# A change to a kernel

A Trainium2 kernel in raw Bass. Each change is traced through the code before it is run; then its result is given, and at the end why.

## The inputs

From the reference program:

~~~python
kernel_name = 'mk_early_fusion_d1_tok_img768_r4_2cabc1'
~~~

The reference program's inputs, by name, type and shape:

~~~text
x: float32 [8, 3, 96, 96]
txt: float32 [8, 512, 192]
L0_tok_W: float32 [192, 768]
L0_tok_b: float32 [192]
L0_attn_Wq: float32 [192, 192]
L0_attn_Wk: float32 [192, 192]
L0_attn_Wv: float32 [192, 192]
L0_attn_Wo: float32 [192, 192]
L0_attn_gammas: float32 [3]
L0_attn_gn_weight: float32 [192]
L0_attn_gn_bias: float32 [192]
L0_ffn_router_w: float32 [16, 192]
L0_ffn_w1: float32 [192, 3072]
L0_ffn_w2: float32 [3072, 192]
~~~

## The kernel

This version passes the check below. Parts that the changes do not touch are left out, as marked.

~~~python
import math
from contextlib import ExitStack
import concourse.bass as bass
from concourse import mybir
F32 = mybir.dt.float32
F32R = mybir.dt.float32r
ALU = mybir.AluOpType
ACT = mybir.ActivationFunctionType
AX = mybir.AxisListType
P = 128
B = 8
D = 192
IMG = 36
TXT = 512
L = IMG + TXT
NT = -(-L // P)
LAST = L - (NT - 1) * P
HALF = L // 2
H = 3
HD = D // H
KT = 6
# ... lines 22 to 24 left out
KEY_LAST = SUMS + NT - 1
LX = (NT - 1) * P + KEY_LAST
WIDTH = [LX - I * P for I in range(NT)]
OFF = [sum(WIDTH[:I]) for I in range(NT)]
PW = sum(WIDTH)
E = 16
EW = [128] * 8 + [256] * 8
TILE_E = [e for e in range(E) for _ in range(EW[e] // P)]
NW = len(TILE_E)
LAST_OF = [max(k for k in range(NW) if TILE_E[k] == e) for e in range(E)]
TOPK = 8
W1_SHARE = NW * P // B
W2_PART = 3
W2_PARTS = NW // W2_PART
TOKENS = B * L
# ... lines 40 to 42 left out
FROM = [sum(WIDTHS[:t]) for t in range(NTT)]
SEG = 4
U_BANK = 3
QK_W, V_W, O_W, R_W = 3 * P, D, D, E
AW = QK_W + V_W + O_W + R_W
DECAY_L = 127 + L + 1
# ... lines 49 to 56 left out
X_BANKS = (1, 6)
QK_BANKS = (4, 1, 6)
SCORE_BANKS = [(0, 7), (3, 2), (0, 6)]
V_BANKS = ((7, NT - 1, 1), (3, 0, 2), (4, 2, 2))
PT_BANKS = [(4, 1, 0, 6), (6, 0, 3, 5), (3, 4, 5, 2)]
# ... lines 62 to 67 stand in the diff
LAST_WO = (4, 5, 2)
LAST_GN = {6: 4, 7: 3}
LAST_O = (4, 3, 2)
Y_ROWS = (P, HD)
ATTEND_TILES = ((0, 3, 4), (1, 2))
ATTEND_W = (2 * P + LAST, 2 * P)
ATTEND_AT = {0: 0, 3: P, 4: 2 * P, 1: ATTEND_W[0], 2: ATTEND_W[0] + P}
PT_AT = {4: 0, 2: L, 3: L + 3 * P, 1: L + 7 * P, 0: L + 9 * P}
def score_at(hh, I):
    two_banks, third = SCORE_BANKS[hh]
    if I in (2, 3):
        return 512 * third + (I - 2) * (L - 2 * P)
# ... lines 80 to 86 stand in the diff
        return scope.enter_context(nc.sbuf_tensor(name, shape, dt))
    def sem(name):
        return ctx.enter_context(nc.semaphore(name))
    with ctx:
        def overlay(first, later):
            made = []
            for group in (first, later):
                scope = ExitStack()
                made.append([sb(name, shape, dt, scope) for name, shape, dt in group])
# ... lines 96 to 99 left out
            size = [sum(4 * math.prod(shape[1:]) for _, shape, _ in group) for group in (first, later)]
# ... lines 101 to 103 left out
        (h,), (res0, res1, res2, *gate) = overlay(
            [("h", [P, B, NT, D], F32)],
            [(f"res{i}", [P, SEG, D], F32) for i in range(3)] + [(f"gate{i}", [P, TW], F32) for i in range(4)])
        res = [res0, res1, res2]
        ident = sb("ident", [P, P])
        ct = sb("ct", [E, TW])
        ps = ctx.enter_context(nc.psum_tensor("ps", [P, 8, 512], F32))
        psf = ps[:, :, :].rearrange("p b n -> p (b n)")
        def sg(name, shape, dt=F32):
            return sb(name, shape, dt, staging)
        aw_raw = sg("aw_raw", [P, 2, AW])
        pat, tokw = sg("pat", [P, KT, B * IMG]), sg("tokw", [P, KT, D])
        tokb = sg("tokb", [P, 2])
        emb = sg("emb", [P, 2, B * IMG])
        gam = sg("gam", [P, H])
        drow = sg("drow", [P, H, DECAY_L])
# ... lines 120 to 138 left out
        v = sb("v", [P, NT, D])
        pt = sb("pt", [P, L + 10 * P])
# ... lines 141 to 143 left out
        (ot0, ot1), (out_a, out_r) = overlay([("ot0", [P, 2, L], F32), ("ot1", [P, 2, L], F32)],
                                             [("out_a", [P, TW], F32), ("out_r", [P, TW], F32)])
        ot = [ot0, ot1]
        out_t = sb("out_t", [P, SEG, HD])
        aw_hi, aw_lo = sb("aw_hi", [P, 2, AW], F32R), sb("aw_lo", [P, 2, AW], F32R)
# ... lines 149 to 153 left out
        y = sb("y", [P, 3, L], F32R)
# ... lines 155 to 172 left out
        top, left = sb("top", [P, SEG, TOPK]), sb("left", [P, SEG, E])
        chosen, tsum, tinv, comb = sb("chosen", [P, SEG, E]), sb("tsum", [P, SEG]), sb("tinv", [P, SEG]), sb("comb", [P, SEG, E])
        decay_rows = nc.dram_tensor("decay_rows", [H, P * DECAY_L], F32).ap()
# ... lines 176 to 182 stand in the diff
        aw_hi_ready, aw_lo_ready = sem("aw_hi_ready"), sem("aw_lo_ready")
        emb_done, emb_copied, embt_done, embt_copied = sem("emb_done"), sem("emb_copied"), sem("embt_done"), sem("embt_copied")
        ln1_var, ln1_rstd, xn_ready = sem("ln1_var"), sem("ln1_rstd"), sem("xn_ready")
        ln2_rstd, ln2_normed = sem("ln2_rstd"), sem("ln2_normed")
        xt_done, xt_ext, xt_hi, xt_lo = sem("xt_done"), sem("xt_ext"), sem("xt_hi"), sem("xt_lo")
        qk_done, qk_hi, qk_lo = sem("qk_done"), sem("qk_hi"), sem("qk_lo")
        v_done, v_copied = sem("v_done"), sem("v_copied")
        s_done, decayed, nm_ready = sem("s_done"), sem("decayed"), sem("nm_ready")
        exp_done, probs_ready = sem("exp_done"), sem("probs_ready")
        pt_done, pt_copied = sem("pt_done"), sem("pt_copied")
        o_done, o_copied = sem("o_done"), sem("o_copied")
        gn_part, gn_sum, gn_var = sem("gn_part"), sem("gn_sum"), sem("gn_var")
        y_coeff, y_hi, y_lo = sem("y_coeff"), sem("y_hi"), sem("y_lo")
        wo_done, wo_added, ln2_var, xn2_ready = sem("wo_done"), sem("wo_added"), sem("ln2_var"), sem("xn2_ready")
        first_normed = sem("first_normed")
        x2t_done, x2_hi, x2_lo = sem("x2t_done"), sem("x2_hi"), sem("x2_lo")
        lg_done, l_sub, l_exp = sem("lg_done"), sem("l_sub"), sem("l_exp")
        comb_ready, ct_done, ct_copied, ct_stored = sem("comb_ready"), sem("ct_done"), sem("ct_copied"), sem("ct_stored")
        tick = {n: sem(f"tick_{n}") for n in ("dve", "pool", "pe")}
        ld_w1, ld_w2, w1_split = sem("ld_w1"), [sem("ld_w2_0"), sem("ld_w2_1")], sem("w1_split")
        rw_ready, w2_split = sem("rw_ready"), sem("w2_split")
        ld_gate = [sem(f"ld_gate{i}") for i in range(4)]
        up_done, gelu_done, gated, act_hi_ready, act_lo_ready = sem("up_done"), sem("gelu_done"), sem("gated"), sem("act_hi_ready"), sem("act_lo_ready")
        down_done, acc_a_copied, acc_r_copied = sem("down_done"), sem("acc_a_copied"), sem("acc_r_copied")
        outt_done, out_ready = sem("outt_done"), sem("out_ready")
        out_stored = [sem(f"out_stored{i}") for i in range(3)]
        h_stored, ld_res = sem("h_stored"), [sem(f"ld_res{i}") for i in range(3)]
# ... lines 210 to 212 left out
        def iterations(body):
            for b in range(B):
                body(b, tail=b > 0, later=b > 1, more=b < B - 1, ahead=b < B - 2)
        LB = B - 1
# ... lines 217 to 220 left out
        def _(sp):
            def load_h(b0, b1, s):
                src = txt[b0:b1]
                sp.dma_start(h[IMG:P, b0:b1, 0, :], src[:, 0:P - IMG, :].rearrange("b p d -> p b d")).then_inc(s, 16)
                for I in range(1, NT - 1):
                    lo = I * P - IMG
# ... lines 227 to 239 stand in the diff
            sp.dma_start(gnb[:, :], gn_b).then_inc(ld_gn, 16)
            sp.wait_ge(decay_built, 1)
            sp.dma_start(decay_rows.rearrange("h (p l) -> p h l", l=DECAY_L), drow[:, :, :]).then_inc(decay_stored, 16)
            sp.wait_ge(decay_stored, 16)
            shifted = decay_rows[:, 127:127 + P * (DECAY_L - 1)].rearrange("h (p l) -> p h l", l=DECAY_L - 1)
            sp.dma_start(decay[:, :, :], shifted[:, :, 0:L]).then_inc(ld_decay, 16)
            def store_ct(t):
                n = width(t)
                sp.wait_ge(ct_copied, t + 1)
                sp.dma_start(comb_dram[:, FROM[t]:FROM[t] + n], ct[:, 0:n]).then_inc(ct_stored, 16)
            def store_h(u):
                sp.wait_ge(wo_added, nth(u, 3, 3))
                dst = h_dram[bass.ds(u * L, L), :]
                src = h[:, bass.ds(u, 1), :, :].rearrange("p a t d -> p (a t) d")
                sp.dma_start(dst[0:(NT - 1) * P, :].rearrange("(t p) d -> p t d", p=P), src[:, 0:NT - 1, :]).then_inc(h_stored, 16)
                sp.dma_start(dst[(NT - 1) * P:L, :], src[0:LAST, NT - 1, :]).then_inc(h_stored, 16)
            def by_segment(ap, t):
                return ap[FROM[t]:FROM[t] + width(t), :].rearrange("(g p) d -> p g d", g=SEG)
            def load_res(t):
                if t >= 3:
                    sp.wait_ge(out_stored[t % 3], 16 * (t // 3))
                r = width(t) // SEG
                sp.dma_start(res[t % 3][:r, :, :], by_segment(h_dram, t)).then_inc(ld_res[t % 3], 16)
            def load_w2(p):
                if p >= 2:
                    sp.wait_ge(w2_split, p - 1)
                sp.dma_start(w2_raw[p % 2], w2[:, p * W2_PART:(p + 1) * W2_PART, :]).then_inc(ld_w2[p % 2], 16)
            def body(b, tail, later, more, ahead):
                if not more:
                    sp.wait_ge(h_stored, 32 * (B - 3))
                    for t in range(3):
                        load_res(t)
                sp.wait_ge(w1_split, nth(b, 1, 1))
                if more:
                    sp.dma_start(w1_raw, w1[:, :, bass.ds((b + 1) * W1_SHARE, W1_SHARE)]).then_inc(ld_w1, 16)
# ... lines 275 to 280 left out
            def gates(t, first, end):
                n = width(t)
                for e in range(first, end):
                    last = LAST_OF[(e - 4) % E] + 1
                    if e >= 4:
                        sp.wait_ge(gated, nth(t, NW, last))
                    elif t:
                        sp.wait_ge(gated, nth(t - 1, NW, last))
                    src = comb_dram[e, FROM[t]:FROM[t] + n].partition_broadcast(P)
                    sp.dma_start(gate[e % 4][:, 0:n], src).then_inc(ld_gate[e % 4], 16)
            def store_out(t):
                sp.wait_ge(out_ready, t + 1)
                r = width(t) // SEG
                sp.dma_start(by_segment(out_rows, t), res[t % 3][:r, :, :]).then_inc(out_stored[t % 3], 16)
            store_ct(0)
            sp.wait_ge(ct_stored, 16)
# ... lines 297 to 313 left out
            sp.wait_ge(h_stored, 32 * B)
            for t in range(1, NTT):
                sp.wait_ge(ct_stored, 16 * (t + 1))
# ... lines 317 to 326 left out
            for i in range(3):
                sp.wait_ge(out_stored[i], 16 * (NTT // 3))
        @block.gpsimd
        def _(pool):
# ... lines 331 to 340 left out
            for t in (0, 1):
                for I in range(1, NT):
                    at = OFF[I] + WIDTH[I] - (NT - 1)
                    last = pool.memset(sc[t][:, at:at + I], 0.0)
# ... lines 345 to 347 left out
            pool.memset(head_mean[0:HD, 0:HD], 1.0 / HD)
            pool.memset(head_mean[HD:P, HD:P], 1.0 / HD)
            pool.drain()
            def rstd_of(b, var_sem, rs, m2, ve, nmean, ready, n=NT):
                pool.wait_ge(var_sem, nth(b, 1, 1))
                pool.tensor_tensor(rs[:, :], ve[:, :], neg_half[:, 0:n], ALU.pow)
                pool.tensor_tensor(nmean[:, :], zeros[:, 0:n], m2[:, :, 0], ALU.subtract)
                pool.drain()
                pool.tensor_tensor(nmean[:, :], nmean[:, :], rs[:, :], ALU.mult).then_inc(ready, 1)
            def twice(normed, n, dst, ready):
                pool.wait_ge(normed, n)
                apart(pool, "pool")
                pool.tensor_copy(dst[:, :, D:256], dst[:, :, P:D]).then_inc(ready, 1)
            def norm_next(b):
# ... lines 362 to 364 left out
                for I in range(NT):
                    r = rows(I)
                    pool.tensor_scalar(xn[:r, I, 0:D], tokens(h, b, I), rstd[:r, I:I + 1], nmr[:r, I:I + 1], ALU.mult, ALU.add)
                pool.drain()
                pool.tensor_copy(xn[:, :, D:256], xn[:, :, P:D]).then_inc(xn_ready, 1)
            def norm_second():
# ... lines 371 to 373 left out
                for g in range(SEG):
                    pool.tensor_scalar(xn2[:r, g, 0:D], res[1][:r, g, :], rstdb[:r, g:g + 1], nmrb[:r, g:g + 1], ALU.mult, ALU.add)
                pool.drain()
                pool.tensor_copy(xn2[:, :, D:256], xn2[:, :, P:D]).then_inc(xn2_ready, 1)
            def halve_w1(b):
                pool.wait_ge(ld_w1, nth(b, 16, 16))
# ... lines 380 to 387 stand in the diff
                    pool.tensor_copy(w1_hi[:, c, cols], w1_raw[:, c, :])
                pool.drain()
                for c in range(2):
                    last = pool.tensor_tensor(w1_lo[:, c, cols], w1_raw[:, c, :], w1_hi[:, c, cols], ALU.subtract)
                last.then_inc(w1_split, 1)
            rstd_of(0, ln1_var, rstd, mv, veps, nmr, ln1_rstd)
            pool.wait_ge(ld_gn, 32)
            def gn_coefficients(t):
# ... lines 396 to 400 left out
                pool.tensor_tensor(gscale[:, :], grstd[:, :], gnw[:, :], ALU.mult)
                pool.drain()
                pool.tensor_tensor(gsub[:, :], gtot[:, :, 0], gscale[:, :], ALU.mult)
                pool.drain()
                pool.tensor_tensor(gshift[:, :], gnb[:, :], gsub[:, :], ALU.subtract).then_inc(y_coeff, 1)
            def y_values(t):
# ... lines 407 to 410 left out
                for i, r in enumerate(Y_ROWS):
                    pool.drain()
                    pool.tensor_scalar(o[:r, i, :], o[:r, i, :], gscale[:r, i:i + 1], gshift[:r, i:i + 1], ALU.mult, ALU.add)
# ... lines 414 to 416 left out
                for i, (lo, hi) in enumerate(((y01_lo, y01_hi), (y2[HD:P, :], y2))):
                    pool.drain()
                    pool.tensor_tensor(lo, o[:Y_ROWS[i], i, :], hi[:Y_ROWS[i], :], ALU.subtract).then_inc(y_lo, 1)
# ... lines 420 to 424 left out
            def split_w2(p):
                part, raw = slice(p * W2_PART, (p + 1) * W2_PART), w2_raw[p % 2]
                pool.wait_ge(ld_w2[p % 2], 16 * (p // 2 + 1))
                if p == 0:
                    pool.wait_ge(exp_done, nth(LB, H, H))
                pool.tensor_copy(w2_hi[:, part, :], raw[:, :, 0:P])
                pool.tensor_copy(w2_r[:, part, :], raw[:, :, P:256])
                pool.drain()
                pool.tensor_tensor(w2_lo[:, part, :], raw[:, :, 0:P], w2_hi[:, part, :], ALU.subtract)
                pool.tensor_tensor(w2_r[:, part, HD:P], raw[:, :, P + HD:256], w2_r[:, part, HD:P],
                                   ALU.subtract).then_inc(w2_split, 1)
            def body(b, tail, later, more, ahead):
# ... lines 437 to 447 left out
                if tail and more:
# ... lines 449 to 464 left out
                second_twice(t)
        @block.scalar
        def _(sc_eng):
# ... lines 468 to 480 stand in the diff
            def second_norm(t, segs=range(SEG)):
                r = width(t) // SEG
                if 0 in segs:
                    a.wait_ge(ln2_rstd, t + 1)
                for g in segs:
                    last = a.activation(xn2[:r, g, 0:D], res[t % 3][:r, g, :], ACT.Identity, bias=nmrb[:r, g:g + 1],
# ... lines 487 to 489 left out
            def norm_apply(b, rs, nmean, rs_ready, dst, normed, tiles=range(NT)):
                a.wait_ge(rs_ready, nth(b, 1, 1))
                for I in tiles:
                    r = rows(I)
                    last = a.activation(dst[:r, I, 0:D], tokens(h, b, I), ACT.Identity, bias=nmean[:r, I:I + 1],
                                        scale=rs[:r, I:I + 1])
                last.then_inc(normed, 1)
            def x_hi(b, c):
                a.wait_ge(xt_ext, nth(b, 2, c + 1))
                at = 512 * X_BANKS[c]
                copy((xa_hi, xb)[c][:, :], psf[:, at:at + LX]).then_inc(xt_hi, 1)
            def two(ap):
                return ap.rearrange("p (a n) -> p a n", a=2)
            def qk_round(b, part):
                dst, p0, i = ((q01_hi[:, :], 0, 0), (k01_hi[:, :], 0, 1), (q2[0:HD, :], 0, 2), (k2_hi[HD:P, :], HD, 2))[part]
                a.wait_ge(qk_done, nth(b, 3, i + 1))
                src = ps[p0:p0 + dst.shape[0], QK_BANKS[i]:QK_BANKS[i] + 2, 0:HALF]
                copy(two(dst), src).then_inc(qk_hi, 1)
            def v_copy(b, parts):
                for i, (bank, t0, n) in enumerate(V_BANKS):
# ... lines 510 to 513 left out
                    src = ps[:r, bank, 0:256 * n].rearrange("p (t d) -> p t d", t=n)
                    copy(v[:r, t0:t0 + n, :], src[:, :, 0:D]).then_inc(v_copied, 1)
            def exps(b, hh, tiles=range(NT)):
                s = hh % 2
                if hh == 0 and not (isinstance(b, int) and b == 0):
                    a.wait_ge(pt_done, nth(b - 1, 4 * H, 4 * H))
                for I in tiles:
                    if I == 0:
                        a.wait_ge(nm_ready, nth(b, 2 * H, 2 * hh + 1))
                    elif I == 1:
                        a.wait_ge(nm_ready, nth(b, 2 * H, 2 * hh + 2))
                        a.activation(zero_score[s][:, :], nm[s][:, :], ACT.Exp)
                    r = rows(I)
                    cols = slice(OFF[I], OFF[I] + WIDTH[I])
                    last = a.activation(pr[s][:r, cols], sc[s][:r, cols], ACT.Exp, bias=nm[s][:r, I:I + 1],
                                        accum_out=row_sum[s][:r, I:I + 1])
                    if I == NT - 1:
                        last.then_inc(exp_done, 1)
            def pt_copy(b, hh, groups=(0, 1, 2, 3), banks=None):
                for g in groups:
                    bank = (banks or PT_BANKS[hh])[g]
                    a.wait_ge(pt_done, nth(b, 4 * H, 4 * hh + g + 1))
                    if g == 0:
                        dst = two(pt[:KEY_LAST, 0:2 * ATTEND_W[0]])[:, :, 0:2 * P]
# ... lines 538 to 546 left out
            def o_copy(b, hh, bank):
                a.wait_ge(o_done, nth(b, 3, hh + 1))
                if hh == 0 and b >= 2:
                    a.wait_ge(y_lo, nth(b - 2, 2, 2))
                at = 0
                for half, n in enumerate(ATTEND_W):
                    p = HD * (hh % 2)
                    last = copy(ot[b % 2][p:p + HD, hh // 2, at:at + n], ps[HD * half:HD * half + HD, bank, 0:n])
                    at += n
                last.then_inc(o_copied, 1)
            def y_of(dst, t, i):
                r = Y_ROWS[i]
                return a.activation(dst[:r, :], ot[t % 2][:r, i, :], ACT.Identity, bias=gshift[:r, i:i + 1], scale=gscale[:r, i:i + 1])
# ... lines 560 to 566 left out
            def x2_round(t, c, bank=U_BANK):
                n = width(t)
                a.wait_ge(x2t_done, nth(t, 2, c + 1))
                copy(x2[t % 2][:, 2 * c, 0:n], ps[:, bank, 0:n]).then_inc(x2_hi, 1)
# ... lines 571 to 574 left out
            def comb_copy(t, bank=U_BANK):
# ... lines 576 to 579 left out
                copy(ct[:, 0:n], ps[0:E, bank, 0:n]).then_inc(ct_copied, 1)
            def body(b, tail, later, more, ahead):
# ... lines 582 to 584 left out
                if tail:
                    o_copy(t, 1, O_BANKS[1])
                qk_round(b, 2)
                qk_round(b, 3)
                if tail:
                    pt_copy(t, 2)
                a.wait_ge(qk_hi, nth(b, 5, 4))
# ... lines 592 to 598 stand in the diff
                exps(b, 1, (1,))
                v_copy(b, (2,))
                exps(b, 1, (2, 3, 4))
                pt_copy(b, 0)
                if tail:
                    o_copy(t, 2, O_BANKS[2])
                if more:
                    exps(b, 2, (0,))
# ... lines 607 to 610 left out
                    exps(b, 2, (1, 2, 3, 4))
                else:
                    x2_round(0, 0, LAST_X2[0])
                    exps(b, 2, (0,))
                    x2_round(0, 1, LAST_X2[1])
                    pt_copy(b, 1)
                    o_copy(b, 0, LAST_O[0])
                    logits_exp(0)
                    exps(b, 2, (1, 2, 3, 4))
# ... lines 620 to 627 stand in the diff
                n = width(j // NW)
                a.wait_ge(up_done, j + 1)
                if j >= 3:
                    a.wait_ge(act_lo_ready, j - 2)
                a.activation(act[j % 3][:, 0:n], ps[:, up_bank(j), 0:n], ACT.Gelu_apprx_tanh).then_inc(gelu_done, 1)
            def act_round(j):
# ... lines 634 to 637 left out
                copy(act_hi[j % 3][:, 0:n], act[j % 3][:, 0:n]).then_inc(act_hi_ready, 1)
            def acc_copy(t):
# ... lines 640 to 645 left out
                copy(out_a[:, 0:n], ps[:, down_banks(t), 0:n]).then_inc(acc_a_copied, 1)
# ... lines 647 to 695 left out
                    beside_first(j)
                else:
                    beside(*divmod(j, NW))
# ... lines 699 to 725 stand in the diff
                norm_join(s6, m2, ve, signal)
            def norm_parts(b, s6, tiles=range(NT)):
                for I in tiles:
# ... lines 729 to 734 left out
            def norm_share(b, rs, nmean, rs_ready, dst, normed):
                dve.wait_ge(rs_ready, nth(b, 1, 1))
                for I in range(NT):
                    r = rows(I)
                    for at, f0 in ((0, 0), (D, P)):
                        if at or I < DVE_TILES:
                            last = dve.tensor_scalar(dst[:r, I, at:at + D - f0], tokens(h, b, I)[:, f0:D],
# ... lines 742 to 761 stand in the diff
            dve.memset(mvb[:, :, :], 1.0)
            dve.memset(vepsb[:, :], 1.0)
            for I in range(NT):
                dve.memset(lower_count[:, I:I + 1], float((P - 1) * I))
            def sub(dst, src, hi):
                return dve.tensor_tensor(dst, src, hi, ALU.subtract)
# ... lines 768 to 774 left out
            def x_lo(b, chunks=(0, 1)):
                for c in chunks:
                    dve.wait_ge(xt_hi, nth(b, 2, c + 1))
                    at = 512 * X_BANKS[c]
                    if c == 0:
                        sub(xa_lo[:, :], psf[:, at:at + LX], xa_hi[:, :]).then_inc(xt_lo, 1)
                    else:
                        sub(xb[HD:P, :], psf[HD:P, at:at + LX], xb[HD:P, :]).then_inc(xt_lo, 1)
            def qk_rest(b):
                for lo, hi, p0, i, made in ((q01_lo[:, :], q01_hi[:, :], 0, 0, 1), (k01_lo[:, :], k01_hi[:, :], 0, 1, 2),
                                            (q2[HD:P, :], q2[0:HD, :], 0, 2, 3), (k2_lo[0:HD, :], k2_hi[HD:P, :], HD, 2, 4)):
                    dve.wait_ge(qk_hi, nth(b, 5, made))
                    src = ps[p0:p0 + lo.shape[0], QK_BANKS[i]:QK_BANKS[i] + 2, 0:HALF]
                    sub(two(lo), src, two(hi)).then_inc(qk_lo, 1)
            def apply_decay(b, hh):
                s = hh % 2
                for I in TILE_ORDER:
                    r, n = rows(I), L - P * I
                    if hh != 1 and I in (0, 2):
                        dve.wait_ge(s_done, nth(b, 4, hh + 1 + I // 2))
                        apart(dve, "dve")
                    at = score_at(hh, I)
                    dve.tensor_tensor_reduce(out=sc[s][:r, OFF[I]:OFF[I] + n], in0=psf[:r, at:at + n],
                                             in1=decay[:r, hh, 0:n], scale=1.0 / 8, scalar=0.0 if I else NEG,
                                             op0=ALU.mult, op1=ALU.max,
                                             accum_out=mx[s][:r, I:I + 1]).then_inc(decayed, 1)
                    if I in (0, 3):
                        dve.drain()
                        cols = slice(0, 1) if I == 0 else slice(1, NT)
                        dve.tensor_scalar(nm[s][:, cols], mx[s][:, cols], -1.0, None, ALU.mult).then_inc(nm_ready, 1)
            def normalise(b, hh):
                s = hh % 2
                dve.wait_ge(exp_done, nth(b, H, hh + 1))
                dve.tensor_tensor(den[s][:, :], zero_score[s][:, :], lower_count[:, :], ALU.mult)
                dve.drain()
                dve.tensor_tensor(den[s][:, :], den[s][:, :], row_sum[s][:, :], ALU.add)
                dve.drain()
                dve.reciprocal(inv_den[s][:, :], den[s][:, :])
                dve.drain()
                for I in range(NT):
                    t = pr[s][:rows(I), OFF[I]:OFF[I] + WIDTH[I]]
                    last = dve.tensor_scalar(t, t, inv_den[s][:rows(I), I:I + 1], None, ALU.mult)
                last.then_inc(probs_ready, 1)
# ... lines 818 to 846 left out
            def add_attention(t, banks, parts=(0, 1, 2)):
                for i in parts:
# ... lines 849 to 851 left out
                    dst = h[:r, bass.ds(t, 1), t0:t0 + n, :].rearrange("p a t d -> p (a t) d")
                    src = ps[:r, bank, 0:256 * n].rearrange("p (t d) -> p t d", t=n)[:, :, 0:D]
                    dve.tensor_tensor(dst, src, dst, ALU.add).then_inc(wo_added, 1)
# ... lines 855 to 871 left out
            def x2_rest(t, c, bank=U_BANK):
                n, dst = width(t), x2[t % 2]
                dve.wait_ge(x2_hi, nth(t, 2, c + 1))
                if c == 0:
                    sub(dst[:, 1, 0:n], ps[:, bank, 0:n], dst[:, 0, 0:n]).then_inc(x2_lo, 1)
                else:
                    sub(dst[HD:P, 2, 0:n], ps[HD:P, bank, 0:n], dst[HD:P, 2, 0:n]).then_inc(x2_lo, 1)
            def wide(ap, n):
                return ap.unsqueeze(2).broadcast_to([ap.shape[0], SEG, n])
            def router_shift(t, bank=U_BANK):
# ... lines 882 to 888 left out
                dve.tensor_tensor(lsub[:r, :, :], lsum[:r, :, :], wide(lmax[:r, :], E), ALU.subtract).then_inc(l_sub, 1)
# ... lines 890 to 901 left out
            def router_weights(t):
# ... lines 903 to 906 left out
                dve.drain()
                dve.tensor_tensor(chosen[:r, :, :], left[:r, :, :], lexp[:r, :, :], ALU.mult)
                dve.drain()
# ... lines 910 to 917 stand in the diff
                if not more:
                    second_norm(0)
                if b == 0:
                    dve.wait_ge(ld_decay, 16)
# ... lines 922 to 932 stand in the diff
                    dve.wait_ge(ln1_rstd, nth(b, 1, 2))
                    norm_stats(b + 2, st6, mv, veps, ln1_var)
                if not more:
                    x2_rest(0, 0, LAST_X2[0])
                    x2_rest(0, 1, LAST_X2[1])
                if tail:
# ... lines 939 to 947 left out
                    router_weights(0)
                if tail:
                    gn_variance(t, GN_BANK if more else LAST_GN[t])
# ... lines 951 to 956 stand in the diff
                n = width(t)
                dve.wait_ge(gelu_done, j + 1)
                dve.wait_ge(ld_gate[e % 4], 16 * (t * (E // 4) + e // 4 + 1))
                dve.tensor_tensor(act[j % 3][:, 0:n], act[j % 3][:, 0:n], gate[e % 4][:, 0:n], ALU.mult).then_inc(gated, 1)
# ... lines 961 to 970 left out
            def add_out(t):
# ... lines 972 to 976 left out
                dve.tensor_tensor(out_t[:r, :, :], rest[:, :, HD:P], hb[:r, :, P:D], ALU.add)
                dve.tensor_tensor(hb[:r, :, 0:P], main, hb[:r, :, 0:P], ALU.add)
                dve.drain()
                dve.tensor_tensor(hb[:r, :, P:D], rest[:, :, 0:HD], out_t[:r, :, :], ALU.add).then_inc(out_ready, 1)
# ... lines 981 to 1041 left out
        def _(pe):
            def mm(dst, w, x, start, stop):
                return pe.matmul(dst, w, x, start=start, stop=stop)
            def series(dst, pairs):
# ... lines 1046 to 1067 stand in the diff
                if isinstance(b, int) and b == 0:
                    pe.wait_ge(first_normed, 2)
                else:
                    pe.wait_ge(xn_ready, nth(b - 1, 1, 1))
                    if b >= 2:
                        pe.wait_ge(o_copied, nth(b - 2, 3, 3))
                for c in range(2):
                    if c == 0 and b >= 3:
                        pe.wait_ge(wo_added, nth(b - 3, 3, 3))
                    if c == 1 and b:
                        pe.wait_ge(pt_copied, nth(b - 1, 4 * H, 4 + 1))
                    for I in range(NT):
                        bank, at = (X_BANKS[c], I * P) if I < NT - 1 else (X_BANKS[c] + 1, 0)
                        last = pe.transpose(ps[:, bank, at:at + P], xn[:, I, c * P:(c + 1) * P], ident[:, :])
                    last.then_inc(xt_done, 1)
# ... lines 1083 to 1088 stand in the diff
                    ah, al, bh, bl = weights(tile * P, (tile + 1) * P)
                    passes = ((ah, xa_hi, xt_hi, 1), (al, xa_hi, None, 0), (ah, xa_lo, xt_lo, 1), (bh, xb, xt_lo, 2), (bl, xb, None, 0))
                    for p, (w, x, written, k) in enumerate(passes):
                        if i == 0 and written:
                            pe.wait_ge(written, nth(b, 2, k))
                        for n in range(2):
                            last = mm(ps[:, bank + n, 0:HALF], w, x[:, n * HALF:(n + 1) * HALF], p == 0, p == len(passes) - 1)
                    last.then_inc(qk_done, 1)
            def values(b):
                ah, al, bh, bl = weights(QK_W, QK_W + V_W)
                for bank, t0, n in V_BANKS:
                    pe.wait_ge(decayed, nth(b, NT * H, NT + 3 if n == 2 else NT))
                    for i in range(n):
                        I = t0 + i
                        r = P if I < NT - 1 else KEY_LAST
                        c = slice(I * P, I * P + r)
                        last = series(ps[:r, bank, 256 * i:256 * i + V_W],
                                      [(xa_hi[:, c], ah), (xa_hi[:, c], al), (xa_lo[:, c], ah), (xb[:, c], bh), (xb[:, c], bl)])
                    last.then_inc(v_done, 1)
            def score_parts(hh, I):
                at = score_at(hh, I)
                cuts = (0, 512, L) if I == 0 else (I * P, L)
# ... lines 1111 to 1116 stand in the diff
                passes = ((q01_hi, k01_hi), (q01_hi, k01_lo), (q01_lo, k01_hi))
                for I in TILE_ORDER:
                    if I == 2:
                        pe.wait_ge(qk_lo, nth(b, 4, 4))
                        if tail:
                            pe.wait_ge(pt_copied, nth(b - 1, 4 * H, 3 * 4))
                    q = slice(I * P, I * P + rows(I))
                    for both in zip(score_parts(0, I), score_parts(1, I)):
                        for i, (a_, b_) in enumerate(passes):
                            for hh, (dst, m0, m1) in enumerate(both):
                                g = slice(HD * hh, HD * hh + HD)
                                last = mm(dst, a_[g, q], b_[g, m0:m1], i == 0, i == len(passes) - 1)
                    if I in (4, 3):
                        last.then_inc(s_done, 1)
            def scores_third(b):
                pe.wait_ge(decayed, nth(b, NT * H, 3))
                pe.wait_ge(qk_hi, nth(b, 5, 5))
                for I in TILE_ORDER:
                    q = slice(I * P, I * P + rows(I))
                    for dst, m0, m1 in score_parts(2, I):
                        last = series(dst, [(q2[:, q], k[:, m0:m1]) for k in (k2_hi, k2_lo)])
                    if I in (4, 3):
                        last.then_inc(s_done, 1)
            def gn_sums(t, bank=GN_BANK):
                pe.wait_ge(gn_part, nth(t, 1, 1))
                mm(ps[:, bank, GN_AT:GN_AT + 4], head_mean[:, :], gmv[:, :, :].rearrange("p i k -> p (i k)"), True, True).then_inc(gn_sum, 1)
            def project(t, banks):
                ah, al, bh, bl = weights(QK_W + V_W, QK_W + V_W + O_W)
                pe.wait_ge(y_lo, nth(t, 2, 1))
                for I in range(NT):
                    r = rows(I)
                    c = slice(ATTEND_AT[I], ATTEND_AT[I] + r)
                    bank, at = banks[I // 2], (I % 2) * 256
# ... lines 1150 to 1156 left out
            def probs_transpose(b, hh, groups=(0, 1, 2, 3), banks=None):
                s = hh % 2
                def tile(bank, at, I, J):
                    n, src = (P if J < NT - 1 else KEY_LAST), OFF[I] + (J - I) * P
                    return pe.transpose(ps[:n, bank, at:at + P], pr[s][:, src:src + n], ident[:, :])
                for g in groups:
                    bank = (banks or PT_BANKS[hh])[g]
                    if g == 0:
                        pe.wait_ge(probs_ready, nth(b, H, hh + 1))
# ... lines 1166 to 1179 left out
            def attend(b, hh, bank):
                c = slice(hh * HD, hh * HD + HD)
                for J, copied in ((4, 2), (2, 2), (3, 3), (1, 4), (0, 4)):
                    pe.wait_ge(pt_copied, nth(b, 4 * H, 4 * hh + copied))
                    k, at = (KEY_LAST if J == NT - 1 else P), PT_AT[J]
                    for half, tiles in enumerate(ATTEND_TILES):
                        n = sum(rows(I) for I in tiles if I <= J)
                        if n:
                            out_ = ps[HD * half:HD * half + HD, bank, 0:n]
# ... lines 1189 to 1216 left out
            def comb_transpose(t, bank=U_BANK):
                r = width(t) // SEG
                pe.wait_ge(comb_ready, t + 1)
                for g in range(SEG):
                    last = pe.transpose(ps[0:E, bank, g * r:(g + 1) * r], comb[:r, g, :], ident[:r, :r])
                last.then_inc(ct_done, 1)
            def up(j):
                t, k = divmod(j, NW)
                n = width(t)
                if j == 0:
                    pe.wait_ge(w1_split, B)
# ... lines 1228 to 1235 left out
                w = slice(k * P, (k + 1) * P)
# ... lines 1237 to 1240 left out
            def body(b, tail, later, more, ahead):
                t = b - 1
                qk(b, tail)
                if tail:
# ... lines 1245 to 1247 left out
                    probs_transpose(t, 2, (0, 1, 2))
                    pe.wait_ge(qk_lo, nth(b, 4, 2))
                    probs_transpose(t, 2, (3,))
# ... lines 1251 to 1259 stand in the diff
                pe.wait_ge(v_copied, nth(b, 3, 3))
                probs_transpose(b, 0, (0,))
                pe.wait_ge(decayed, nth(b, NT * H, 2 * NT + 3))
                probs_transpose(b, 0, (1, 2))
                pe.wait_ge(decayed, nth(b, NT * H, 3 * NT))
                probs_transpose(b, 0, (3,))
                if not more:
                    pe.wait_ge(pt_copied, nth(b, 4 * H, 2))
                    x2_transpose(0, 0, LAST_X2[0])
                attend(b, 0, O_BANKS[0])
                if not more:
                    pe.wait_ge(wo_added, nth(b - 2, 3, 3))
                    x2_transpose(0, 1, LAST_X2[1])
# ... lines 1273 to 1278 stand in the diff
                probs_transpose(b, 1, (3,))
                if more:
                    x_transpose(b + 1)
                    attend(b, 1, O_BANKS[1])
                else:
                    logits(0, LAST_X2[1])
                    pe.wait_ge(pt_copied, nth(b, 4 * H, 4 + 3))
                    attend(b, 1, LAST_O[1])
                    pe.wait_ge(o_copied, nth(b, 3, 1))
                if tail:
# ... lines 1289 to 1295 left out
            def down(j):
# ... lines 1297 to 1309 left out
                mm(ps[:, bank, 0:n], w2_hi[:, k, :], hi, first, False)
                mm(ps[:, bank, 0:n], w2_lo[:, k, :], hi, False, False)
                mm(ps[:, bank, 0:n], w2_hi[:, k, :], lo, False, last_k)
                mm(ps[:, bank + 1, 0:n], w2_r[:, k, :], hi, first, False)
                mm(ps[:, bank + 1, 0:n], w2_r[:, k, :], lo, False, last_k).then_inc(down_done, 1)
# ... lines 1315 to 1322 left out
            def beside_first(k):
                if k == 0:
                    pe.wait_ge(gn_var, nth(LB - 1, 1, 1))
                    probs_transpose(LB, 2, (0, 1), LAST_PT2)
                    pe.wait_ge(pt_copied, nth(LB, 4 * H, 2 * 4 + 2))
# ... lines 1328 to 1378 left out
def kernel(x, txt, L0_tok_W, L0_tok_b, L0_attn_Wq, L0_attn_Wk, L0_attn_Wv, L0_attn_Wo, L0_attn_gammas,
# ... lines 1380 to 1384 left out
    img = f(x).reshape(B, 3, 6, 16, 6, 16).transpose(1, 3, 5, 0, 2, 4).reshape(KT, P, B * IMG)
    wq, wk, wv, wo, wr = f(L0_attn_Wq).T, f(L0_attn_Wk).T, f(L0_attn_Wv).T, f(L0_attn_Wo).T, f(L0_ffn_router_w).T
    q2, k2 = wq[:, 128:], wk[:, 128:]
    attn = np.concatenate([wq[:, 0:128], wk[:, 0:128], q2, k2, wv, wo, wr], axis=1)
    w2 = f(L0_ffn_w2).reshape(NW, P, D).transpose(1, 0, 2)
# ... lines 1390 to 1396 stand in the diff
        "gammas": f(L0_attn_gammas),
        "gn_w": columns(f(L0_attn_gn_weight)),
        "gn_b": columns(f(L0_attn_gn_bias)),
        "attn_w": _stack(np, attn),
        "w1": _stack(np, f(L0_ffn_w1)),
        "w2": np.concatenate([w2, w2[:, :, 128:]], axis=2),
# ... lines 1403 to 1405 left out
    args = [nc.dram_tensor(n, a.shape, F32, kind="ExternalInput").ap() for n, a in arrays.items()]
    out = nc.dram_tensor("out", (B, L, D), F32, kind="ExternalOutput").ap()
    early_fusion(nc, *args, out)
    r = run_bass_kernel_spmd(nc, [arrays], core_ids=[0])
    return r.results[0]["out"]
~~~

## The check

Each version is built for the chip and then run in the instruction-level simulator with its race detector on. The run must end, and the outputs must be finite and agree with the reference within bounds. A version can fail by a data race, a semaphore race, a deadlock, NaN or inf, wrong values, a read of memory that it has not written, or a refusal by the build. The simulator fills memory that was never written with NaN and refuses most reads of bytes that still belong to an earlier tile.

## Change 1, to the kernel above

~~~diff
--- before.py
+++ after.py
@@ -62,6 +62,8 @@
 O_BANKS = (4, 0, 5)
 WO_BANKS = (2, 3, 7)
 GN_BANK = 3
+IMG_REST = 5
+IMG_BANKS = (2, 5, 2, 7, 3)
 TILE_ORDER = (0, 1, 4, 2, 3)
 LAST_X2 = (1, 7)
 LAST_PT2 = (4, 5, 4, 5)
@@ -80,7 +82,7 @@
     return 512 * two_banks + {0: 0, 1: L, 4: L + L - P}[I]
 def nth(b, per, k):
     return b * per + k
-def early_fusion(nc, patches, txt, tok_w, tok_b, gammas, gn_w, gn_b, attn_w, w1, w2, out):
+def early_fusion(nc, first_patches, patches, txt, tok_w, tok_b, gammas, gn_w, gn_b, attn_w, w1, w2, out):
     ctx = ExitStack()
     staging = ExitStack()
     def sb(name, shape, dt=F32, scope=ctx):
@@ -176,7 +178,7 @@
         comb_dram = nc.dram_tensor("comb_dram", [E, TOKENS], F32).ap()
         h_dram = nc.dram_tensor("h_dram", [TOKENS, D], F32).ap()
         out_rows = out.rearrange("b l d -> (b l) d")
-        ld_aw, ld_pat, ld_gam, ld_gn = sem("ld_aw"), [sem("ld_pat0"), sem("ld_pat1")], sem("ld_gam"), sem("ld_gn")
+        ld_aw, ld_pat, ld_gam, ld_gn = [sem("ld_aw0"), sem("ld_aw1")], [sem("ld_pat0"), sem("ld_pat1"), sem("ld_pat2")], sem("ld_gam"), sem("ld_gn")
         ld_h0, ld_h = sem("ld_h0"), sem("ld_h")
         consts = sem("consts")
         decay_built, decay_stored, ld_decay = sem("decay_built"), sem("decay_stored"), sem("ld_decay")
@@ -227,13 +229,15 @@
                     sp.dma_start(h[:, b0:b1, I, :], src[:, lo:lo + P, :].rearrange("b p d -> p b d")).then_inc(s, 16)
                 sp.dma_start(h[0:LAST, b0:b1, NT - 1, :], src[:, TXT - LAST:TXT, :].rearrange("b p d -> p b d")).then_inc(s, 16)
             sp.dma_start(gam[:, :], gammas.partition_broadcast(P)).then_inc(ld_gam, 16)
+            sp.dma_start(pat[:, :, 0:IMG], first_patches).then_inc(ld_pat[0], 16)
             for i in range(2):
                 part = slice(i * KT // 2, (i + 1) * KT // 2)
-                sp.dma_start(pat[:, part, :], patches[:, part, :]).then_inc(ld_pat[i], 16)
                 sp.dma_start(tokw[:, part, :], tok_w[:, part, :]).then_inc(ld_pat[i], 16)
             sp.dma_start(tokb[:, :], tok_b).then_inc(ld_pat[1], 16)
             load_h(0, 1, ld_h0)
-            sp.dma_start(aw_raw[:, :, :], attn_w).then_inc(ld_aw, 16)
+            sp.dma_start(aw_raw[:, :, 0:QK_W], attn_w[:, :, 0:QK_W]).then_inc(ld_aw[0], 16)
+            sp.dma_start(pat[:, :, IMG:B * IMG], patches).then_inc(ld_pat[2], 16)
+            sp.dma_start(aw_raw[:, :, QK_W:AW], attn_w[:, :, QK_W:AW]).then_inc(ld_aw[1], 16)
             load_h(1, B, ld_h)
             sp.dma_start(w1_raw, w1[:, :, 0:W1_SHARE]).then_inc(ld_w1, 16)
             sp.dma_start(gnw[:, :], gn_w).then_inc(ld_gn, 16)
@@ -380,8 +384,8 @@
                 pool.wait_ge(probs_ready, nth(b, H, 1))
                 apart(pool, "pool")
                 if isinstance(b, int) and b == 0:
-                    pool.wait_ge(aw_lo_ready, 1)
-                    pool.wait_ge(embt_copied, 1)
+                    pool.wait_ge(aw_lo_ready, 2)
+                    pool.wait_ge(embt_copied, 5)
                     pool.wait_ge(ld_decay, 16)
                 cols = bass.ds(b * W1_SHARE, W1_SHARE)
                 for c in range(2):
@@ -468,13 +472,18 @@
             a = sc_eng
             def copy(dst, src):
                 return a.activation(dst, src, ACT.Copy)
-            a.wait_ge(ld_aw, 16)
-            copy(aw_hi[:, :, :], aw_raw[:, :, :]).then_inc(aw_hi_ready, 1)
+            def embedded(dst, src, i):
+                return a.activation(dst, src, ACT.Identity, bias=tokb[:dst.shape[0], i:i + 1])
+            def weights_hi(i):
+                cols = slice(*((0, QK_W), (QK_W, AW))[i])
+                a.wait_ge(ld_aw[i], 16)
+                copy(aw_hi[:, :, cols], aw_raw[:, :, cols]).then_inc(aw_hi_ready, 1)
             a.wait_ge(emb_done, 1)
-            a.activation(emb[:, 0, :], ps[:, 0, 0:B * IMG], ACT.Identity, bias=tokb[:, 0:1])
-            a.activation(emb[0:HD, 1, :], ps[0:HD, 1, 0:B * IMG], ACT.Identity, bias=tokb[0:HD, 1:2]).then_inc(emb_copied, 1)
+            embedded(emb[:, 0, 0:IMG], ps[:, 0, 0:IMG], 0)
+            embedded(emb[0:HD, 1, 0:IMG], ps[0:HD, 1, 0:IMG], 1).then_inc(emb_copied, 1)
+            weights_hi(0)
             def round_router():
-                a.wait_ge(aw_lo_ready, 1)
+                a.wait_ge(aw_lo_ready, 2)
                 for i, w in enumerate((aw_hi, aw_lo)):
                     last = copy(rw[:, :, i, :], w[:, :, QK_W + V_W + O_W:AW])
                 last.then_inc(rw_ready, 1)
@@ -592,7 +601,11 @@
                 copy(k2_hi[0:HD, :], k2_hi[HD:P, :]).then_inc(qk_hi, 1)
                 if not more:
                     second_norm(0)
-                exps(b, 0)
+                exps(b, 0, (0, 1))
+                if not tail:
+                    a.wait_ge(emb_done, 3)
+                    embedded(emb[0:HD, 1, IMG:B * IMG], ps[0:HD, IMG_REST, 0:(B - 1) * IMG], 1).then_inc(emb_copied, 1)
+                exps(b, 0, (2, 3, 4))
                 v_copy(b, (0,))
                 exps(b, 1, (0,))
                 v_copy(b, (1,))
@@ -620,8 +633,11 @@
                     comb_copy(0, LAST_X2[1])
                     o_copy(b, 1, LAST_O[1])
             norm_apply(0, rstd, nmr, ln1_rstd, xn, first_normed, range(DVE_TILES, NT))
+            weights_hi(1)
             x_hi(0, 0)
             x_hi(0, 1)
+            a.wait_ge(emb_done, 2)
+            embedded(emb[:, 0, IMG:B * IMG], ps[:, 0, 0:(B - 1) * IMG], 0).then_inc(emb_copied, 1)
             round_router()
             iterations(body)
             def gelu(j):
@@ -699,27 +715,29 @@
             acc_copy(NTT - 1)
         @block.vector
         def _(dve):
-            dve.memset(drow[:, :, :], 0.0)
-            dve.drain()
+            dve.memset(drow[:, :, 0:P - 1], 0.0)
             dve.memset(drow[:, :, 127:128], 1.0)
             dve.wait_ge(ld_gam, 16)
             for hh in range(H):
                 dve.tensor_copy(drow[:, hh, 128:129], gam[:, hh:hh + 1])
-            n = 1
-            while n < L - 1:
-                m = min(n, L - 1 - n)
-                dve.drain()
-                for hh in range(H):
-                    last = dve.tensor_scalar(drow[:, hh, 128 + n:128 + n + m], drow[:, hh, 128:128 + m],
-                                             drow[:, hh, 127 + n:128 + n], None, ALU.mult)
-                n += m
-            last.then_inc(decay_built, 1)
+            def decay_powers(n, end):
+                while n < end:
+                    m = min(n, L - 1 - n)
+                    dve.drain()
+                    for hh in range(H):
+                        last = dve.tensor_scalar(drow[:, hh, 128 + n:128 + n + m], drow[:, hh, 128:128 + m],
+                                                 drow[:, hh, 127 + n:128 + n], None, ALU.mult)
+                    n += m
+                return last
+            decay_powers(1, 128)
             dve.memset(mv[:, :, :], 1.0)
             dve.memset(gmv[:, :, :], 0.0)
             dve.memset(k2_lo[HD:P, :].bitcast(F32), 0.0)
             dve.memset(xn[:, NT - 1, :], 0.0)
-            dve.wait_ge(aw_hi_ready, 1)
-            dve.tensor_tensor(aw_lo[:, :, :], aw_raw[:, :, :], aw_hi[:, :, :], ALU.subtract).then_inc(aw_lo_ready, 1)
+            def weights_lo(i):
+                cols = slice(*((0, QK_W), (QK_W, AW))[i])
+                dve.wait_ge(aw_hi_ready, i + 1)
+                dve.tensor_tensor(aw_lo[:, :, cols], aw_raw[:, :, cols], aw_hi[:, :, cols], ALU.subtract).then_inc(aw_lo_ready, 1)
             def norm_stats(b, s6, m2, ve, signal):
                 norm_parts(b, s6)
                 dve.drain()
@@ -742,20 +760,21 @@
                                                      rs[:r, I:I + 1], nmean[:r, I:I + 1], ALU.mult, ALU.add)
                 last.then_inc(normed, 1)
             def image_tokens(i):
-                return dve.tensor_copy(h[0:IMG, 2 * i:2 * i + 2, 0, :],
-                                       ps[0:IMG, 2 + i, 0:2 * D].rearrange("p (b d) -> p b d", b=2))
+                dve.wait_ge(embt_done, i + 1)
+                b0, n = (0, 1, 3, 5, 7)[i], (1, 2, 2, 2, 1)[i]
+                src = ps[0:IMG, IMG_BANKS[i], 0:n * D].rearrange("p (b d) -> p b d", b=n)
+                dve.tensor_copy(h[0:IMG, b0:b0 + n, 0, :], src).then_inc(embt_copied, 1)
             dve.wait_ge(ld_h0, 16 * NT)
             norm_parts(0, st6, range(1, NT))
-            dve.wait_ge(embt_done, 1)
+            decay_powers(128, 256)
             image_tokens(0)
             dve.drain()
             norm_parts(0, st6, (0,))
             dve.drain()
             norm_join(st6, mv, veps, ln1_var)
-            for i in range(1, B // 2):
-                last = image_tokens(i)
-            last.then_inc(embt_copied, 1)
+            decay_powers(256, L - 1).then_inc(decay_built, 1)
             norm_share(0, rstd, nmr, ln1_rstd, xn, first_normed)
+            weights_lo(0)
             for t in (0, 1):
                 dve.memset(mx[t][:, :], 0.0)
                 dve.memset(row_sum[t][:, :], 1.0)
@@ -910,8 +929,6 @@
                 dve.tensor_tensor(comb[:r, :, :], chosen[:r, :, :], wide(tinv[:r, :], E), ALU.mult).then_inc(comb_ready, 1)
             def body(b, tail, later, more, ahead):
                 t = b - 1
-                if isinstance(b, int) and b == 0:
-                    dve.wait_ge(ld_h, 16 * NT)
                 qk_rest(b)
                 if tail:
                     gn_stats(t, 0)
@@ -922,11 +939,19 @@
                     dve.wait_ge(consts, 3)
                 apply_decay(b, 0)
                 apply_decay(b, 1)
+                normalise(b, 0)
                 if not tail:
+                    dve.wait_ge(ld_h, 16 * NT)
+                    image_tokens(1)
+                    image_tokens(2)
+                    dve.drain()
                     norm_stats(1, st6, mv, veps, ln1_var)
-                normalise(b, 0)
                 apply_decay(b, 2)
                 normalise(b, 1)
+                if not tail:
+                    image_tokens(3)
+                    image_tokens(4)
+                    dve.drain()
                 if later:
                     add_attention(b - 2, WO_BANKS)
                 if ahead:
@@ -951,6 +976,7 @@
                 normalise(b, 2)
             x_ext(0)
             x_lo(0)
+            weights_lo(1)
             iterations(body)
             def weigh(j):
                 t, e = j // NW, TILE_E[j % NW]
@@ -1046,22 +1072,28 @@
                 for i, (w, x) in enumerate(pairs):
                     last = mm(dst, w, x, i == 0, i == len(pairs) - 1)
                 return last
-            for k in range(KT):
-                if k == 0:
-                    pe.wait_ge(ld_pat[0], 32)
-                if k == KT // 2:
-                    pe.wait_ge(ld_pat[1], 48)
-                for bank, f0, f1 in ((0, 0, P), (1, P, D)):
-                    last = mm(ps[0:f1 - f0, bank, 0:B * IMG], tokw[:, k, f0:f1], pat[:, k, :], k == 0, k == KT - 1)
-            last.then_inc(emb_done, 1)
+            def embed(part, bank, n0, n1):
+                f0, f1 = ((0, P), (P, D))[part]
+                for k in range(KT):
+                    if n0 == 0 and part == 0 and k in (0, KT // 2):
+                        pe.wait_ge(ld_pat[2 * k // KT], 32)
+                    last = mm(ps[0:f1 - f0, bank, 0:n1 - n0], tokw[:, k, f0:f1], pat[:, k, n0:n1], k == 0, k == KT - 1)
+                return last
+            def image_transpose(i):
+                b0, n = (0, 1, 3, 5, 7)[i], (1, 2, 2, 2, 1)[i]
+                for j in range(n):
+                    c = slice((b0 + j) * IMG, (b0 + j + 1) * IMG)
+                    out_ = ps[0:IMG, IMG_BANKS[i], j * D:j * D + D]
+                    pe.transpose(out_[:, 0:P], emb[:, 0, c], ident[:, :])
+                    last = pe.transpose(out_[:, P:D], emb[0:HD, 1, c], ident[0:HD, 0:HD])
+                last.then_inc(embt_done, 1)
+            embed(0, 0, 0, IMG)
+            embed(1, 1, 0, IMG).then_inc(emb_done, 1)
             pe.wait_ge(emb_copied, 1)
             pe.wait_ge(consts, 2)
-            for b in range(B):
-                at = (b % 2) * D
-                pe.transpose(ps[0:IMG, 2 + b // 2, at:at + P], emb[:, 0, b * IMG:(b + 1) * IMG], ident[:, :])
-                last = pe.transpose(ps[0:IMG, 2 + b // 2, at + P:at + D], emb[0:HD, 1, b * IMG:(b + 1) * IMG], ident[0:HD, 0:HD])
-            last.then_inc(embt_done, 1)
-            pe.wait_ge(aw_lo_ready, 1)
+            image_transpose(0)
+            pe.wait_ge(ld_pat[2], 16)
+            embed(0, 0, IMG, B * IMG).then_inc(emb_done, 1)
             def weights(c0, c1):
                 return aw_hi[:, 0, c0:c1], aw_lo[:, 0, c0:c1], aw_hi[:, 1, c0:c1], aw_lo[:, 1, c0:c1]
             def x_transpose(b):
@@ -1083,6 +1115,8 @@
             def qk(b, tail):
                 for i in range(3):
                     tile, bank = i, QK_BANKS[i]
+                    if i == 0 and not tail:
+                        pe.wait_ge(aw_lo_ready, 1)
                     if i == 0 and tail:
                         pe.wait_ge(o_copied, nth(b - 1, 3, 1))
                         pe.wait_ge(pt_copied, nth(b - 1, 4 * H, 4 * 2))
@@ -1111,6 +1145,8 @@
                 return [(psf[:rows(I), at + m0 - I * P:at + m1 - I * P], m0, m1) for m0, m1 in zip(cuts, cuts[1:])]
             def scores_pair(b, tail):
                 pe.wait_ge(qk_lo, nth(b, 4, 2))
+                if not tail:
+                    pe.wait_ge(emb_copied, 2)
                 if tail:
                     pe.wait_ge(o_copied, nth(b - 1, 3, 2))
                     pe.wait_ge(pt_copied, nth(b - 1, 4 * H, 2 * 4 + 2))
@@ -1251,9 +1287,21 @@
                 scores_pair(b, tail)
                 if tail:
                     attend(t, 2, O_BANKS[2])
+                else:
+                    embed(1, IMG_REST, IMG, B * IMG).then_inc(emb_done, 1)
                 scores_third(b)
+                if not tail:
+                    pe.wait_ge(emb_copied, 3)
+                    image_transpose(1)
+                    pe.wait_ge(decayed, 2 * NT)
+                    image_transpose(2)
+                    pe.wait_ge(aw_lo_ready, 2)
                 values(b)
                 pe.wait_ge(decayed, nth(b, NT * H, 2 * NT))
+                if not tail:
+                    pe.wait_ge(v_copied, 2)
+                    image_transpose(3)
+                    image_transpose(4)
                 if later:
                     pe.wait_ge(v_copied, nth(b, 3, 2))
                     project(b - 2, WO_BANKS)
@@ -1273,6 +1321,8 @@
                 probs_transpose(b, 1, (0, 1))
                 if later:
                     pe.wait_ge(wo_added, nth(b - 2, 3, 2))
+                elif not tail:
+                    pe.wait_ge(embt_copied, 5)
                 probs_transpose(b, 1, (2,))
                 if tail:
                     pe.wait_ge(o_copied, nth(t, 3, 3))
@@ -1390,7 +1440,8 @@
     def columns(vec):
         return np.stack([vec[0:128], np.concatenate([vec[128:192], vec[128:192]])], axis=1)
     arrays = {
-        "patches": img.transpose(1, 0, 2),
+        "first_patches": img.transpose(1, 0, 2)[:, :, 0:IMG],
+        "patches": img.transpose(1, 0, 2)[:, :, IMG:],
         "txt": f(txt),
         "tok_w": f(L0_tok_W).T.reshape(KT, P, D).transpose(1, 0, 2),
         "tok_b": columns(f(L0_tok_b)),
~~~

### Trace

1. Hunks in order.
- Constants: `IMG_REST = 5`, `IMG_BANKS = (2, 5, 2, 7, 3)`; the signature gains `first_patches`.
- Semaphores: `ld_aw` becomes two, `ld_pat` three.
- SP: patches split at column IMG, attention weights split at QK_W.
- Pool: `aw_lo_ready` 2 and `embt_copied` 5.
- ACT: `embedded`, `weights_hi`, three embedding copies, exps of head 0 split.
- DVE: smaller `drow` memset, `decay_powers` in three calls, `weights_lo`, five `image_tokens`, `ld_h` wait moved, `normalise(b, 0)` moved up.
- PE: `embed` in three calls, `image_transpose` in five, new waits on `aw_lo_ready`, `emb_copied`, `v_copied`, `embt_copied`.
- Host: two patch arrays.

2. Load counts. `ld_pat[0]` receives `first_patches` and tokw part 0, which makes 32. `ld_pat[1]` receives tokw part 1 and `tokb`, also 32. In `embed(0, 0, 0, IMG)`, k=0 waits on index 0 and k=3 on index 2*3//6=1, both for 32. `ld_pat[2]` gets 16 and PE waits 16. Every wait is for the full total, so no partial completion can meet it. ACT's read of `tokb` follows `emb_done` 1, hence `ld_pat[1]`. The host order first_patches, patches, txt matches the signature, with 36 and 252 columns.

3. Startup banks. The first embed uses banks 0 and 1; ACT reads them and raises `emb_copied` to 1. PE then writes bank 2 with image 0, and bank 0 with the remaining 252 columns of part 0. Does `x_transpose(0)` (banks 1, 2, 6, 7) hit image 0 in bank 2? It waits `first_normed` 2, and DVE raises its share after `image_tokens(0)`. ACT reads bank 0 at `emb_done` 2 and makes `emb_copied` 2; `scores_pair` for b=0 waits for that before writing banks 0 and 1.

4. Bank 5. `qk(0)` puts q01 in banks 4 and 5. `scores_pair` waits `qk_lo` 2, so both the ACT and DVE reads are over. Scores occupy 0, 1, 7 and 3, 4, 2; `embed(1, 5, 36, 288)` therefore lands in a free bank. ACT waits `emb_done` 3 and makes `emb_copied` 3. PE waits for 3 before image 1 overwrites bank 5, and both halves of `emb` are then complete.

5. Other image banks. Image 2 in bank 2 waits `decayed` 10, the end of both heads' five tiles, which frees head 1's third bank. Image 3 in bank 7 and image 4 in bank 3 wait `v_copied` 2, and ACT copies V bank 7 first, bank 3 second. Bank 5's head 1 group 3 transpose and bank 3's group 2 transpose follow `embt_copied` 5. Group 0 and 1 of head 1 use banks 6 and 0, untouched by images. `x_transpose(1)` reaches 2 and 7 later still.

6. Cycles? ACT, after exps of tiles 0 and 1, waits `emb_done` 3, which PE raises without any wait on exps. DVE `normalise(0)` needs `exp_done` 1, then `image_tokens(1)`, `(2)` need `embt_done` 3, whose PE waits are `emb_copied` 3 and `decayed` 10, already raised. `apply_decay(2)` follows; PE has issued `scores_third` earlier. `values` needs `aw_lo_ready` 2, raised by DVE before its body. PE waits `v_copied` 2; ACT reaches it through exps(1, tile 0), which needs decay of head 1 only. `image_tokens(4)` needs `embt_done` 5, reachable. Pool's wait for `embt_copied` 5 is not needed by any of these. No cycle shows in the printed lines.

7. Token values. `image_tokens` covers batches 0; 1, 2; 3, 4; 5, 6; 7. `norm_stats(1)` follows images 1 and 2 plus `ld_h` 16*NT and a drain. `norm_stats(2)` needs batch 2, written by image 1. `norm_stats(3)` comes in body 1, after image 2. The DVE writes and DVE statistics are separated by `dve.drain()`. Rows 0:36 of tile 0 are disjoint from the text DMA's rows 36:128.

8. Weight halves. ACT splits columns 0:384, then the rest; DVE's `weights_lo(0)` waits 1 and `weights_lo(1)` waits 2. `qk(0)` waits `aw_lo_ready` 1, `values` and `round_router` wait 2. ACT's `weights_hi(1)` precedes `x_hi`, and DVE reaches `weights_lo(1)` after `x_lo(0)`, which is satisfiable.

9. Staging reuse: `emb` and `pat` now live until mid body 0. Pool's halving of w1 waits for `embt_copied` 5 and `aw_lo_ready` 2. Which other tensors share the space is on left-out lines, 120 to 138, so nothing is decided there.

10. Decay table. L = 36+512 = 548, and DECAY_L = 127+548+1 = 676, so columns 0..675 exist. The old code zeroed all of them. The new `dve.memset(drow[:, :, 0:P - 1], 0.0)` writes 0..126, then column 127 gets 1 and 128 gets gamma. Powers: `decay_powers(1, 128)` runs n=1, 2, ..., 64; the next call n=128; the last n=256 (m = min(256, 291) = 256) and n=512 (m = min(512, 35) = 35). The last write is columns 640..674. Who writes column 675? No printed line.

11. Who reads column 675? SP issues `sp.dma_start(decay_rows.rearrange("h (p l) -> p h l", l=DECAY_L), drow[:, :, :])`, all 676 columns, on 128 partitions and 3 heads. So 384 never-written words are read and copied to DRAM. Does it reach values? `shifted` at (p, j) is flat 127+675p+j = 676p+(127+j-p); the in-row column peaks at 127+547 = 674 and bottoms at 0. Column 675 is never used in arithmetic, so outputs stay correct. The read itself remains: a DMA source holding the simulator's NaN fill, where the check names a read of unwritten memory as a failure.

12. Weighing. The bank reuse, counts and token order close by the quoted waits. The one certain defect on every schedule is the whole-tensor `drow` store with column 675 unwritten. It is harmless to values, so a checker that ignores DMA sources would let the version through, and that is the main doubt. Under the stated check it should be refused as an uninitialised read at the store into `decay_rows`, early in the run.

Verdict before the run: it reads memory that it has not written, or goes out of bounds (chance of passing: 40 in 100).

### Result

The version read memory that it had not written, or went out of bounds.

~~~text
RuntimeError: Attempt to read data for sbuf tensor drow (id: 23) accessed memory that's partially uninitialized
~~~

## Trying a fix

Steps 10 and 11 found this fault: `drow` in the message is the table whose column 675 nothing writes, and the full-width store into `decay_rows` reads it. A repair can define that column before `decay_built`; clearing it beside the shortened memset keeps the store and address arithmetic.

~~~diff
--- before.py
+++ after.py
@@ -717,4 +717,5 @@
         def _(dve):
             dve.memset(drow[:, :, 0:P - 1], 0.0)
+            dve.memset(drow[:, :, DECAY_L - 1:DECAY_L], 0.0)
             dve.memset(drow[:, :, 127:128], 1.0)
             dve.wait_ge(ld_gam, 16)
~~~

Columns 0 to 126, 127, 128, 129 to 674 and 675 are now each written once, so the store reads only defined words. The new memset overlaps no other write, and the drains in `decay_powers` put it before `decay_built`. No count or space total changes. The remaining risk is a fault that the early stop hid, in bank reuse during batch 0 or in staging on left-out lines; the quoted waits close the printed part. Chance of passing: 84 in 100.

The patched version passed the check.

The pass confirms that column 675 was the fault that stopped the run and that no later one shows; the patched version was not run on a chip. The patch cures it: the store's source is now written in full, and the memset runs before `decay_built` without a new wait. It adds one short memset and takes back nothing else of the change. The bank and staging hunks passed only together.

## Why change 1 failed

The rule comes from the check: a DMA source counts as a read, and may not touch SBUF bytes that nothing wrote. Before the change, `dve.memset(drow[:, :, :], 0.0)` covered every column, so the full-width store was safe even where the powers never reached. A chip would likely not be harmed (not run), since `shifted` never loads the stray word into `decay`. This objection is the checker's.

The trace in hindsight. The forecast was right. Steps 10 and 11 decided it, with the right column, reader and harmlessness.

Step 1 miscounts twice. "`embed` in three calls": the diff has four, `embed(0, 0, 0, IMG)`, `embed(1, 1, 0, IMG)`, `embed(0, 0, IMG, B * IMG)` and `embed(1, IMG_REST, IMG, B * IMG)`. "three embedding copies": there are four `embedded` calls, with three increments of `emb_copied`. Neither bears on the verdict.

The result settles the doubt in step 12 whether a DMA source is checked. Step 9 rested on left-out lines and left the overlay open. The patched version passes with the same bank and wait changes, so the simulator raised nothing against steps 3 to 8.

To carry over. When a whole-tensor memset is narrowed to the part that arithmetic needs, work out which columns the remaining writes cover, gaps as well as the last column, and compare them with the full extent of every later read, including a DMA that stores padding nobody uses.
